# A change to a kernel

A Trainium2 kernel in raw Bass. Each change is traced through the code before it is run; then its result is given, and at the end why.

## The inputs

The reference program's inputs, by name, type and shape:

~~~text
dense_ctx: float32 [512, 16]
ids: int32 [512, 40]
tbl_0: float32 [12500, 32]
tbl_1: float32 [125000, 32]
tbl_2: float32 [1250, 32]
tbl_3: float32 [12500, 32]
tbl_4: float32 [125000, 32]
tbl_5: float32 [1250, 32]
tbl_6: float32 [12500, 32]
tbl_7: float32 [12500, 32]
tbl_8: float32 [12500, 32]
tbl_9: float32 [125000, 32]
tbl_10: float32 [125000, 32]
tbl_11: float32 [12500, 32]
tbl_12: float32 [12500, 32]
tbl_13: float32 [125000, 32]
tbl_14: float32 [1250, 32]
tbl_15: float32 [1250, 32]
tbl_16: float32 [1250, 32]
tbl_17: float32 [12500, 32]
tbl_18: float32 [1000, 32]
tbl_19: float32 [1000, 32]
tbl_20: float32 [1000, 32]
tbl_21: float32 [1000, 32]
tbl_22: float32 [12500, 32]
tbl_23: float32 [1250, 32]
tbl_24: float32 [12500, 32]
tbl_25: float32 [1000, 32]
tbl_26: float32 [1000, 32]
tbl_27: float32 [12500, 32]
tbl_28: float32 [1000, 32]
tbl_29: float32 [1000, 32]
tbl_30: float32 [1250, 32]
tbl_31: float32 [125000, 32]
tbl_32: float32 [12500, 32]
tbl_33: float32 [12500, 32]
tbl_34: float32 [12500, 32]
tbl_35: float32 [1250, 32]
tbl_36: float32 [1000, 32]
tbl_37: float32 [1250, 32]
tbl_38: float32 [1000, 32]
tbl_39: float32 [1000, 32]
W_top1: float32 [796, 512]
b_top1: float32 [512]
W_top2: float32 [512, 256]
b_top2: float32 [256]
W_top3: float32 [256, 1]
L0_rec_bilinear_matrices: float32 [780, 32, 32]
~~~

## The kernel

This version passes the check below.

~~~python
from contextlib import ExitStack
import numpy as np
import concourse.bass as bass
from concourse import mybir
F32 = mybir.dt.float32
F32R = mybir.dt.float32r
I32 = mybir.dt.int32
ALU = mybir.AluOpType
ACT = mybir.ActivationFunctionType
P = 128
H = P // 2
BATCH, FIELDS, DIM = 512, 40, 32
DENSE = 16
HID1, HID2 = 512, 256
BT = BATCH // P
CH = P // DIM
CHUNKS = FIELDS // CH
QUADS = CHUNKS * (CHUNKS + 1) // 2
QZ = DIM // CH
ZC = -(-QUADS // QZ)
NB1, NB2 = HID1 // P, HID2 // P
BLK = 2
PQ = CH * BLK
PIECES = -(-QUADS // PQ)
TCOLS = CH * DIM
QCOLS = CH * TCOLS
FIELD_ORDER = list(range(FIELDS))
GATHER_SLOTS, SPLIT_SLOTS, EMB_SLOTS = 3, 1, 2
PROD_SLOTS = 3
STACK_SLOTS = 2
RAW_SLOTS = 1
PART_SLOTS = 2
STEPS = 1 + CH // 2
LEAD = [0, 0, 0, 0, 0, 0, 0, 0, 1, 4]
assert QUADS % QZ != 0 and (QZ - 1) * CH == DIM - CH
def first_quad(c):
    return c * (c + 1) // 2
def steps_done(c, s):
    return STEPS * c + s + 1
def tiles_of(c, r):
    return min(CH, CH * c + CH - 1 - CH * r)
def walk():
    order = [("turn", 0)]
    for c in range(CHUNKS):
        for r in range(c + 1):
            if c + 1 < CHUNKS and r == c + 1 - LEAD[c + 1]:
                order.append(("turn", c + 1))
            order.append(("quad", c, r))
        if c + 1 < CHUNKS and LEAD[c + 1] == 0:
            order.append(("turn", c + 1))
    return order
def build(nc, ids, tables, m_raw, w1, b1, w2, b2, w3, dense_t, ident, sel_z, sel_dense, out):
    order = walk()
    with ExitStack() as ctx:
        def sb(name, shape, dt=F32):
            return ctx.enter_context(nc.sbuf_tensor(name, shape, dt))
        def sem(name):
            return ctx.enter_context(nc.semaphore(name))
        ids_sb = sb("ids_sb", [P, BT * FIELDS], I32)
        gathered = sb("gathered", [P, GATHER_SLOTS, BT, CH * DIM])
        split = sb("split", [P, SPLIT_SLOTS, BT, CH, 2, DIM], F32R)
        emb_t = sb("emb_t", [P, EMB_SLOTS, BATCH])
        x_stack = sb("x_stack", [P, FIELDS - 1, BATCH], F32R)
        raw = sb("raw", [P, RAW_SLOTS, BLK, QCOLS])
        m_hi = sb("m_hi", [P, PART_SLOTS, BLK, QCOLS], F32R)
        m_lo = sb("m_lo", [P, PART_SLOTS, BLK, QCOLS], F32R)
        m_stack = sb("m_stack", [P, STACK_SLOTS, BLK, CH, QCOLS], F32R)
        prod = sb("prod", [P, PROD_SLOTS, CH, BATCH])
        z_sb = sb("z_sb", [P, ZC, BATCH])
        w1_sb = sb("w1_sb", [P, ZC, HID1])
        w2_sb = sb("w2_sb", [P, NB1, HID2])
        w3_sb = sb("w3_sb", [P, NB2])
        b1_sb = sb("b1_sb", [P, NB1])
        b2_sb = sb("b2_sb", [P, NB2])
        dense_sb = sb("dense_sb", [P, BATCH])
        ident_sb = sb("ident_sb", [P, P])
        ident_r = sb("ident_r", [P, P], F32R)
        sel_z_sb = sb("sel_z_sb", [P, 2 * DIM - CH])
        sel_dense_sb = sb("sel_dense_sb", [P, CH, DIM])
        y_sb = sb("y_sb", [1, BATCH])
        h1_sb = prod[:, (QUADS - 3) % PROD_SLOTS, :, :]
        h2_sb = prod[:, (QUADS - 2) % PROD_SLOTS, 0:NB2, :]
        y_ps = [ctx.enter_context(nc.psum_tensor(f"y_ps{h}", [P, 2, BATCH], F32)) for h in range(2)]
        z_ps = ctx.enter_context(nc.psum_tensor("z_ps", [P, BATCH], F32))
        turn_ps = ctx.enter_context(nc.psum_tensor("turn_ps", [P, BATCH], F32))
        h1a_ps = ctx.enter_context(nc.psum_tensor("h1a_ps", [P, 2, BATCH], F32))
        h1_ps = [h1a_ps[:, 0, :], h1a_ps[:, 1, :], turn_ps[:, :], y_ps[1][:, 1, :]]
        h2_ps = [y_ps[0][:, 0, :], y_ps[0][:, 1, :]]
        ids_landed = sem("ids_landed")
        ident_landed = sem("ident_landed")
        sel_landed = sem("sel_landed")
        w1_landed = sem("w1_landed")
        tail_landed = sem("tail_landed")
        dense_zeroed = sem("dense_zeroed")
        dense_landed = sem("dense_landed")
        rows_landed = [sem(f"rows_landed{c}") for c in range(CHUNKS)]
        raw_landed = [sem(f"raw_landed{s}") for s in range(RAW_SLOTS)]
        stack_landed = [sem(f"stack_landed{s}") for s in range(STACK_SLOTS)]
        ident_rounded = sem("ident_rounded")
        rows_hi = sem("rows_hi")
        rows_lo = sem("rows_lo")
        m_hi_done = sem("m_hi_done")
        m_lo_done = sem("m_lo_done")
        turned = sem("turned")
        copied = sem("copied")
        y_ready = sem("y_ready")
        prod_ready = sem("prod_ready")
        quad_summed = sem("quad_summed")
        z_copied = sem("z_copied")
        h1_ready = sem("h1_ready")
        relu1_act, relu1_dve = sem("relu1_act"), sem("relu1_dve")
        h2_ready = sem("h2_ready")
        relu2_act, relu2_dve = sem("relu2_act"), sem("relu2_dve")
        logit_ready = sem("logit_ready")
        logit_copied = sem("logit_copied")
        out_written = sem("out_written")
        ROWS_INC = 16 * CH * BT
        STACK_INC = 16 * CH * 4
        block = ctx.enter_context(nc.Block())
        @block.sync
        def _(sp):
            def load_raw(k):
                sp.dma_start(raw[:, k % RAW_SLOTS, :, :], m_raw[:, BLK * k:BLK * k + BLK, :]).then_inc(raw_landed[k % RAW_SLOTS], 16)
            sp.dma_start(ids_sb[:, :], ids.rearrange("(t p) f -> p t f", p=P)).then_inc(ids_landed, 16)
            load_raw(0)
            sp.dma_start(ident_sb[:, :], ident).then_inc(ident_landed, 16)
            sp.dma_start(sel_z_sb[:, :], sel_z).then_inc(sel_landed, 16)
            sp.dma_start(sel_dense_sb[:, :, :], sel_dense).then_inc(sel_landed, 16)
            for k in range(PIECES):
                sp.wait_ge(m_lo_done, k + 1)
                if k + RAW_SLOTS < PIECES:
                    load_raw(k + RAW_SLOTS)
                if k >= STACK_SLOTS:
                    sp.wait_ge(y_ready, 2 * PQ * (k - STACK_SLOTS + 1))
                for s in range(CH):
                    src = slice(DIM * s, DIM * s + DIM)
                    for copy in range(4):
                        part = (m_hi, m_hi, m_lo, m_lo)[copy]
                        sp.dma_start(m_stack[DIM * copy:DIM * copy + DIM, k % STACK_SLOTS, :, s, :].bitcast(F32),
                                     part[src, k % PART_SLOTS, :, :].bitcast(F32)
                                     ).then_inc(stack_landed[k % STACK_SLOTS], 16)
                if k == 0:
                    sp.dma_start(w1_sb[:, :, :], w1.rearrange("(c p) n -> p c n", p=P)).then_inc(w1_landed, 16)
                    sp.wait_ge(dense_zeroed, 1)
                    for s in range(CH):
                        sp.dma_start(dense_sb[DIM * s:DIM * s + CH, :], dense_t[s]).then_inc(dense_landed, 16)
                    sp.dma_start(w2_sb[:, :, :], w2.rearrange("(c p) n -> p c n", p=P)).then_inc(tail_landed, 16)
                    sp.dma_start(w3_sb[:, :], w3).then_inc(tail_landed, 16)
                    sp.dma_start(b1_sb[:, :], b1).then_inc(tail_landed, 16)
                    sp.dma_start(b2_sb[:, :], b2).then_inc(tail_landed, 16)
            sp.wait_ge(logit_copied, 1)
            sp.dma_start(out.rearrange("(a b) o -> a (b o)", a=1), y_sb[:, :]).then_inc(out_written, 16)
            sp.wait_ge(out_written, 16)
        @block.gpsimd
        def _(pool):
            pool.memset(dense_sb[:, :], 0.0).then_inc(dense_zeroed, 1)
            pool.wait_ge(ids_landed, 16)
            for c in range(CHUNKS):
                if c >= GATHER_SLOTS:
                    pool.wait_ge(turned, steps_done(c - GATHER_SLOTS, 0))
                    pool.wait_ge(rows_lo, c - GATHER_SLOTS + 1)
                for j in range(CH):
                    f = FIELD_ORDER[CH * c + j]
                    for t in range(BT):
                        pool.indirect_dma_start(
                            out=gathered[:, c % GATHER_SLOTS, t, DIM * j:DIM * j + DIM], out_offset=None,
                            in_=tables[f][:, :],
                            in_offset=bass.IndirectOffsetOnAxis(
                                ap=ids_sb[:, FIELDS * t + f:FIELDS * t + f + 1], axis=0),
                        ).then_inc(rows_landed[c], 16)
        @block.scalar
        def _(act):
            act.wait_ge(ident_landed, 16)
            nc.scalar.copy(ident_r[:, :], ident_sb[:, :]).then_inc(ident_rounded, 1)
            def m_part(k):
                act.wait_ge(raw_landed[k % RAW_SLOTS], 16 * (k // RAW_SLOTS + 1))
                if k >= PART_SLOTS:
                    j = k - PART_SLOTS
                    act.wait_ge(stack_landed[j % STACK_SLOTS], STACK_INC * (j // STACK_SLOTS + 1))
                nc.scalar.copy(m_hi[:, k % PART_SLOTS, :, :], raw[:, k % RAW_SLOTS, :, :]).then_inc(m_hi_done, 1)
            def turn(c):
                act.wait_ge(rows_landed[c], ROWS_INC)
                if c >= SPLIT_SLOTS:
                    act.wait_ge(turned, STEPS * (c - SPLIT_SLOTS + 1))
                nc.scalar.copy(split[:, c % SPLIT_SLOTS, :, :, 0, :],
                               gathered[:, c % GATHER_SLOTS, :, :].rearrange("p t (j d) -> p t j d", d=DIM)
                               ).then_inc(rows_hi, 1)
                act.wait_ge(turned, steps_done(c, 0))
                if c >= EMB_SLOTS:
                    act.wait_ge(prod_ready, 2 * first_quad(c - EMB_SLOTS + 1))
                nc.scalar.copy(emb_t[:, c % EMB_SLOTS, :], turn_ps[:, :]).then_inc(copied, 1)
                for s in range(CH // 2):
                    act.wait_ge(turned, steps_done(c, 1 + s))
                    for j in range(2 * s, min(2 * s + 2, FIELDS - 1 - CH * c)):
                        parts = turn_ps[H * (j % 2):H * (j % 2) + H, :]
                        for copy in range(2):
                            last = nc.scalar.copy(x_stack[H * copy:H * copy + H, CH * c + j, :], parts)
                    last.then_inc(copied, 1)
            for k in range(STACK_SLOTS):
                m_part(k)
            m = 0
            for what in order:
                if what[0] == "turn":
                    turn(what[1])
                    continue
                if m % PQ == PQ - 1 and m // PQ + STACK_SLOTS < PIECES:
                    m_part(m // PQ + STACK_SLOTS)
                if m % QZ == 2 and m > QZ:
                    act.wait_ge(quad_summed, m - 2)
                    nc.scalar.copy(z_sb[:, m // QZ - 1, :], z_ps[:, :]).then_inc(z_copied, 1)
                m += 1
            act.wait_ge(quad_summed, QUADS)
            nc.scalar.copy(z_sb[:, ZC - 1, :], z_ps[:, :]).then_inc(z_copied, 1)
            act.wait_ge(tail_landed, 16 * 4)
            for n in range(0, NB1, 2):
                act.wait_ge(h1_ready, n + 1)
                nc.scalar.activation(h1_sb[:, n, :], h1_ps[n], ACT.Relu, bias=b1_sb[:, n:n + 1]).then_inc(relu1_act, 1)
            act.wait_ge(h2_ready, 1)
            nc.scalar.activation(h2_sb[:, 0, :], h2_ps[0], ACT.Relu, bias=b2_sb[:, 0:1]).then_inc(relu2_act, 1)
            act.wait_ge(logit_ready, 1)
            nc.scalar.copy(y_sb[:, :], z_ps[0:1, :]).then_inc(logit_copied, 1)
        @block.vector
        def _(dve):
            def m_part(k):
                dve.wait_ge(m_hi_done, k + 1)
                nc.vector.tensor_tensor(m_lo[:, k % PART_SLOTS, :, :], raw[:, k % RAW_SLOTS, :, :],
                                        m_hi[:, k % PART_SLOTS, :, :].bitcast(F32), ALU.subtract).then_inc(m_lo_done, 1)
            def turn(c):
                dve.wait_ge(rows_hi, c + 1)
                nc.vector.tensor_tensor(split[:, c % SPLIT_SLOTS, :, :, 1, :],
                                        gathered[:, c % GATHER_SLOTS, :, :].rearrange("p t (j d) -> p t j d", d=DIM),
                                        split[:, c % SPLIT_SLOTS, :, :, 0, :].bitcast(F32),
                                        ALU.subtract).then_inc(rows_lo, 1)
            for k in range(STACK_SLOTS):
                m_part(k)
            m = 0
            for what in order:
                if what[0] == "turn":
                    turn(what[1])
                    continue
                c, r = what[1:]
                if m % PQ == PQ - 1 and m // PQ + STACK_SLOTS < PIECES:
                    m_part(m // PQ + STACK_SLOTS)
                if r == 0:
                    dve.wait_ge(copied, steps_done(c, 0))
                for h in range(2):
                    n = min(2, tiles_of(c, r) - 2 * h)
                    if h == 0 and m >= PROD_SLOTS:
                        dve.wait_ge(quad_summed, m - PROD_SLOTS + 1)
                    dve.wait_ge(y_ready, 2 * m + h + 1)
                    nc.vector.tensor_tensor(prod[:, m % PROD_SLOTS, 2 * h:2 * h + n, :], y_ps[h][:, 0:n, :],
                                            emb_t[:, c % EMB_SLOTS:c % EMB_SLOTS + 1, :].broadcast_to([P, n, BATCH]),
                                            ALU.mult).then_inc(prod_ready, 1)
                m += 1
            dve.wait_ge(tail_landed, 16 * 4)
            for n in range(1, NB1, 2):
                dve.wait_ge(h1_ready, n + 1)
                nc.vector.tensor_scalar(h1_sb[:, n, :], h1_ps[n], b1_sb[:, n:n + 1], 0.0, ALU.add,
                                        ALU.max).then_inc(relu1_dve, 1)
            dve.wait_ge(h2_ready, 2)
            nc.vector.tensor_scalar(h2_sb[:, 1, :], h2_ps[1], b2_sb[:, 1:2], 0.0, ALU.add,
                                    ALU.max).then_inc(relu2_dve, 1)
        @block.tensor
        def _(pe):
            def turn_step(c, s):
                n = steps_done(c, s) - 1
                if n:
                    pe.wait_ge(copied, n)
                if s == 0:
                    pe.wait_ge(rows_landed[c], ROWS_INC)
                if s == 1:
                    pe.wait_ge(rows_lo, c + 1)
                for t in range(BT):
                    cols = turn_ps[:, P * t:P * t + P]
                    if s == 0:
                        mm = nc.tensor.matmul(cols, gathered[:, c % GATHER_SLOTS, t, :], ident_sb[:, :],
                                              start=True, stop=True)
                    else:
                        rows = split[:, c % SPLIT_SLOTS, t, 2 * s - 2:2 * s, :, :].rearrange("p j h d -> p (j h d)")
                        mm = nc.tensor.matmul(cols, rows, ident_r[:, :], start=True, stop=True)
                mm.then_inc(turned, 1)
            def turn(c):
                for s in range(STEPS):
                    turn_step(c, s)
            def bilinear(m, c, r, h):
                k = m // PQ
                if h == 0 and m % PQ == 0:
                    pe.wait_ge(stack_landed[k % STACK_SLOTS], STACK_INC * (k // STACK_SLOTS + 1))
                if h == 0 and r == c:
                    pe.wait_ge(copied, STEPS * (c + 1))
                if m:
                    pe.wait_ge(prod_ready, 2 * (m - 1) + h + 1)
                for t in range(2 * h, min(2 * h + 2, tiles_of(c, r))):
                    mm = nc.tensor.matmul(y_ps[h][:, t - 2 * h, :],
                                          m_stack[:, k % STACK_SLOTS, m % PQ // CH, m % CH, TCOLS * t:TCOLS * t + TCOLS],
                                          x_stack[:, CH * r + t, :], start=True, stop=True)
                mm.then_inc(y_ready, 1)
            def sum_quad(m, tiles):
                k = m % QZ
                if k == 0 and m:
                    pe.wait_ge(z_copied, m // QZ)
                if m == QZ * (ZC - 1):
                    pe.wait_ge(dense_landed, 16 * CH)
                    for q in range(CH):
                        nc.tensor.matmul(z_ps[DIM * q:DIM * q + DIM, :], sel_dense_sb[:, q, :], dense_sb[:, :],
                                         start=True, stop=False)
                pe.wait_ge(prod_ready, 2 * m + 2)
                for t in range(tiles):
                    first = m < QZ * (ZC - 1) and (k == 0 or (m == 1 and t == CH - 1))
                    last = k == QZ - 1 or m == QUADS - 1 or (m == QUADS - 2 and t == CH - 1)
                    mm = nc.tensor.matmul(z_ps[DIM * t:DIM * t + DIM, :],
                                          sel_z_sb[:, CH * (QZ - 1 - k):CH * (QZ - 1 - k) + DIM],
                                          prod[:, m % PROD_SLOTS, t, :], start=first,
                                          stop=last)
                mm.then_inc(quad_summed, 1)
            def hidden1(zc, n):
                pe.wait_ge(z_copied, zc + 1)
                mm = nc.tensor.matmul(h1_ps[n], w1_sb[:, zc, P * n:P * n + P], z_sb[:, zc, :],
                                      start=(zc == 0), stop=(zc == ZC - 1))
                if zc == ZC - 1:
                    mm.then_inc(h1_ready, 1)
            pe.wait_ge(ident_landed, 16)
            pe.wait_ge(ident_rounded, 1)
            last_turn = max(n for n, what in enumerate(order) if what[0] == "turn")
            todo2 = list(range(ZC - 1))
            m = 0
            unsummed = []
            pe.wait_ge(sel_landed, 32)
            for n, what in enumerate(order):
                if what[0] == "turn":
                    turn(what[1])
                    continue
                c, r = what[1:]
                bilinear(m, c, r, 0)
                if len(unsummed) == 2:
                    sum_quad(*unsummed.pop(0))
                bilinear(m, c, r, 1)
                unsummed.append((m, tiles_of(c, r)))
                if m % QZ == 3 and m > QZ:
                    if m // QZ == 1:
                        pe.wait_ge(w1_landed, 16)
                    hidden1(m // QZ - 1, 0)
                    hidden1(m // QZ - 1, 1)
                if n > last_turn and c == CHUNKS - 1 and todo2 and QZ * (todo2[0] + 1) + 2 < m:
                    if todo2[0] == 0:
                        pe.wait_ge(copied, STEPS * CHUNKS)
                    hidden1(todo2.pop(0), 2)
                m += 1
            pe.wait_ge(prod_ready, 2 * (QUADS - 1))
            sum_quad(*unsummed.pop(0))
            for zc in range(2):
                hidden1(zc, 3)
            sum_quad(*unsummed.pop(0))
            for zc in todo2:
                hidden1(zc, 2)
            for zc in range(2, ZC - 1):
                hidden1(zc, 3)
            for n in range(NB1):
                hidden1(ZC - 1, n)
            pe.wait_ge(tail_landed, 16 * 4)
            for k in range(NB1):
                pe.wait_ge((relu1_act, relu1_dve)[k % 2], k // 2 + 1)
                for n in range(NB2):
                    mm = nc.tensor.matmul(h2_ps[n], w2_sb[:, k, P * n:P * n + P], h1_sb[:, k, :],
                                          start=(k == 0), stop=(k == NB1 - 1))
                    if k == NB1 - 1:
                        mm.then_inc(h2_ready, 1)
            for n in range(NB2):
                pe.wait_ge((relu2_act, relu2_dve)[n], 1)
                mm = nc.tensor.matmul(z_ps[0:1, :], w3_sb[:, n:n + 1], h2_sb[:, n, :], start=(n == 0), stop=(n == NB2 - 1))
            mm.then_inc(logit_ready, 1)
def layouts(w_top1, dense_ctx, bilinear):
    pair = {}
    for i in range(FIELDS):
        for j in range(i + 1, FIELDS):
            pair[i, j] = len(pair)
    m_raw = np.zeros((CH, DIM, PIECES * BLK, CH, CH, DIM), bilinear.dtype)
    w1 = np.zeros((ZC * P, w_top1.shape[1]), w_top1.dtype)
    for c in range(CHUNKS):
        for j in range(CH):
            for i in range(CH * c + j):
                m, t = first_quad(c) + i // CH, i % CH
                a, b = FIELD_ORDER[i], FIELD_ORDER[CH * c + j]
                p = pair[min(a, b), max(a, b)]
                m_raw[m % CH, :, m // CH, t, j] = bilinear[p] if a < b else bilinear[p].T
                w1[P * (m // QZ) + DIM * t + CH * (m % QZ) + j] = w_top1[p]
    for f in range(DENSE):
        w1[P * (ZC - 1) + DIM * (f // CH) + DIM - CH + f % CH] = w_top1[len(pair) + f]
    dense_t = np.ascontiguousarray(dense_ctx.T.reshape(CH, CH, BATCH).transpose(1, 0, 2))
    return m_raw.reshape(P, PIECES * BLK, QCOLS), w1, dense_t
def selectors():
    sel_z = np.zeros((P, 2 * DIM - CH), np.float32)
    sel_dense = np.zeros((P, CH, DIM), np.float32)
    for p in range(P):
        sel_z[p, DIM - CH + p // DIM] = 1
    for q in range(CH):
        for s in range(CH):
            sel_dense[DIM * s + q, q, DIM - CH + s] = 1
    return np.eye(P, dtype=np.float32), sel_z, sel_dense
def kernel(**inputs):
    import concourse.bacc as _bacc
    from concourse.bass_utils import run_bass_kernel_spmd as _run
    given = {name: np.asarray(a) for name, a in inputs.items()}
    m_raw, w1, dense_t = layouts(given["W_top1"], given["dense_ctx"], given["L0_rec_bilinear_matrices"])
    ident, sel_z, sel_dense = selectors()
    laid = {"ids": given["ids"]}
    for f in range(FIELDS):
        laid[f"tbl_{f}"] = given[f"tbl_{f}"]
    laid["m_raw"] = m_raw
    laid["w1"] = w1
    laid["b1"] = given["b_top1"].reshape(NB1, P).T
    laid["w2"] = given["W_top2"]
    laid["b2"] = given["b_top2"].reshape(NB2, P).T
    laid["w3"] = given["W_top3"].reshape(NB2, P).T
    laid["dense_t"] = dense_t
    laid["ident"] = ident
    laid["sel_z"] = sel_z
    laid["sel_dense"] = sel_dense
    nc = _bacc.Bacc("TRN2", target_bir_lowering=False, num_devices=1)
    arrays, aps = {}, {}
    for name, a in laid.items():
        a = np.ascontiguousarray(a)
        arrays[f"in_{name}"] = a
        aps[name] = nc.dram_tensor(f"in_{name}", a.shape, mybir.dt.from_np(a.dtype), kind="ExternalInput").ap()
    out = nc.dram_tensor("out_0", (BATCH, 1), F32, kind="ExternalOutput").ap()
    build(nc, aps["ids"], [aps[f"tbl_{f}"] for f in range(FIELDS)], aps["m_raw"], aps["w1"], aps["b1"], aps["w2"],
          aps["b2"], aps["w3"], aps["dense_t"], aps["ident"], aps["sel_z"], aps["sel_dense"], out)
    r = _run(nc, [arrays], core_ids=[0])
    return r.results[0]["out_0"]
~~~

## The check

Each version is built for the chip and then run in the instruction-level simulator with its race detector on. The run must end, and the outputs must be finite and agree with the reference within bounds. A version can fail by a data race, a semaphore race, a deadlock, NaN or inf, wrong values, a read of memory that it has not written, or a refusal by the build. The simulator fills memory that was never written with NaN and refuses most reads of bytes that still belong to an earlier tile.

## Change 1, to the kernel above

~~~diff
--- before.py
+++ after.py
@@ -24,32 +24,55 @@
 PIECES = -(-QUADS // PQ)
 TCOLS = CH * DIM
 QCOLS = CH * TCOLS
-FIELD_ORDER = list(range(FIELDS))
-GATHER_SLOTS, SPLIT_SLOTS, EMB_SLOTS = 3, 1, 2
+SMALL = 1000
+LOOKED = [18, 19, 20, 21, 25, 26, 28, 29]
+FIELD_ORDER = LOOKED + [f for f in range(FIELDS) if f not in LOOKED]
+LC = len(LOOKED) // CH
+KT = -(-SMALL // P)
+ONEHOT_SLOTS = 8
+GATHER_SLOTS, EMB_SLOTS = 3, 2
 PROD_SLOTS = 3
 STACK_SLOTS = 2
 RAW_SLOTS = 1
 PART_SLOTS = 2
 STEPS = 1 + CH // 2
-LEAD = [0, 0, 0, 0, 0, 0, 0, 0, 1, 4]
+LEAD = {c: (0, [0] * STEPS) for c in range(LC, CHUNKS)}
+LEAD[CHUNKS - 2] = (2, [1, 1, 0])
+LEAD[CHUNKS - 1] = (6, [4, 3, 2])
+PARTIAL = 4
 assert QUADS % QZ != 0 and (QZ - 1) * CH == DIM - CH
 def first_quad(c):
     return c * (c + 1) // 2
 def steps_done(c, s):
-    return STEPS * c + s + 1
+    return c + 1 if c < LC else LC + STEPS * (c - LC) + s + 1
 def tiles_of(c, r):
     return min(CH, CH * c + CH - 1 - CH * r)
 def walk():
-    order = [("turn", 0)]
+    order, summed = [], 0
     for c in range(CHUNKS):
         for r in range(c + 1):
-            if c + 1 < CHUNKS and r == c + 1 - LEAD[c + 1]:
-                order.append(("turn", c + 1))
-            order.append(("quad", c, r))
-        if c + 1 < CHUNKS and LEAD[c + 1] == 0:
-            order.append(("turn", c + 1))
+            left = c + 1 - r
+            m = first_quad(c) + r
+            if LC <= c + 1 < CHUNKS:
+                split_at, steps_at = LEAD[c + 1]
+                if left == split_at:
+                    order.append(("split", c + 1))
+                order += [("turn", c + 1, s) for s in range(STEPS) if steps_at[s] == left]
+            order.append(("quad", m, c, r))
+            summed = max(summed, m - 1)
+            if m % PQ == PQ - 1 and m // PQ + STACK_SLOTS < PIECES:
+                order.append(("piece", m // PQ + STACK_SLOTS))
+            if m % QZ == 1 and m > QZ:
+                order.append(("z", m // QZ - 1))
+            if m % QZ == 2 and m > QZ:
+                order += [("hidden", m // QZ - 1, n) for n in range(2)]
+        if LC <= c + 1 < CHUNKS:
+            split_at, steps_at = LEAD[c + 1]
+            if split_at == 0:
+                order += [("flush",), ("split", c + 1)]
+            order += [("turn", c + 1, s) for s in range(STEPS) if steps_at[s] == 0]
     return order
-def build(nc, ids, tables, m_raw, w1, b1, w2, b2, w3, dense_t, ident, sel_z, sel_dense, out):
+def build(nc, ids, ids_rows, small, row_of, tables, m_raw, w1, b1, w2, b2, w3, dense_t, ident, sel_z, sel_dense, sel_emb, out):
     order = walk()
     with ExitStack() as ctx:
         def sb(name, shape, dt=F32):
@@ -58,7 +81,7 @@
             return ctx.enter_context(nc.semaphore(name))
         ids_sb = sb("ids_sb", [P, BT * FIELDS], I32)
         gathered = sb("gathered", [P, GATHER_SLOTS, BT, CH * DIM])
-        split = sb("split", [P, SPLIT_SLOTS, BT, CH, 2, DIM], F32R)
+        split = sb("split", [P, BT, CH, 2, DIM], F32R)
         emb_t = sb("emb_t", [P, EMB_SLOTS, BATCH])
         x_stack = sb("x_stack", [P, FIELDS - 1, BATCH], F32R)
         raw = sb("raw", [P, RAW_SLOTS, BLK, QCOLS])
@@ -77,7 +100,17 @@
         ident_r = sb("ident_r", [P, P], F32R)
         sel_z_sb = sb("sel_z_sb", [P, 2 * DIM - CH])
         sel_dense_sb = sb("sel_dense_sb", [P, CH, DIM])
-        y_sb = sb("y_sb", [1, BATCH])
+        row_of_sb = sb("row_of_sb", [P, KT])
+        sel_emb_sb = sb("sel_emb_sb", [P, 2 * P - DIM])
+        sel_emb_r = sb("sel_emb_r", [P, 2 * P - DIM], F32R)
+        y_sb = emb_t[0:1, CHUNKS % EMB_SLOTS, :]
+        looked_ids = prod[:, :, :, :].rearrange("p a b c -> p (a b c)")[:, 0:len(LOOKED) * BATCH].bitcast(I32)
+        small_sb = z_sb[:, :, :].rearrange("p a b -> p (a b)")[:, 0:len(LOOKED) * KT * DIM].rearrange(
+            "p (f k d) -> p f k d", f=len(LOOKED), k=KT)
+        parts_at, onehot_at = 4 * CH, 6 * CH
+        small_parts = x_stack[:, parts_at:onehot_at, :].rearrange("p a b -> p (a b)").rearrange(
+            "p (f k h d) -> p f k h d", f=len(LOOKED), k=KT, h=2)
+        onehot = x_stack[:, onehot_at:onehot_at + ONEHOT_SLOTS, :]
         h1_sb = prod[:, (QUADS - 3) % PROD_SLOTS, :, :]
         h2_sb = prod[:, (QUADS - 2) % PROD_SLOTS, 0:NB2, :]
         y_ps = [ctx.enter_context(nc.psum_tensor(f"y_ps{h}", [P, 2, BATCH], F32)) for h in range(2)]
@@ -86,6 +119,7 @@
         h1a_ps = ctx.enter_context(nc.psum_tensor("h1a_ps", [P, 2, BATCH], F32))
         h1_ps = [h1a_ps[:, 0, :], h1a_ps[:, 1, :], turn_ps[:, :], y_ps[1][:, 1, :]]
         h2_ps = [y_ps[0][:, 0, :], y_ps[0][:, 1, :]]
+        look_ps = [h1a_ps[:, 0, :], h1a_ps[:, 1, :], z_ps[:, :]]
         ids_landed = sem("ids_landed")
         ident_landed = sem("ident_landed")
         sel_landed = sem("sel_landed")
@@ -96,7 +130,14 @@
         rows_landed = [sem(f"rows_landed{c}") for c in range(CHUNKS)]
         raw_landed = [sem(f"raw_landed{s}") for s in range(RAW_SLOTS)]
         stack_landed = [sem(f"stack_landed{s}") for s in range(STACK_SLOTS)]
-        ident_rounded = sem("ident_rounded")
+        ids_rows_landed = [sem(f"ids_rows_landed{c}") for c in range(LC)]
+        small_landed = sem("small_landed")
+        row_of_landed = sem("row_of_landed")
+        consts_rounded = sem("consts_rounded")
+        small_hi, small_lo = sem("small_hi"), sem("small_lo")
+        onehot_ready = sem("onehot_ready")
+        onehot_used = sem("onehot_used")
+        looked_copied = sem("looked_copied")
         rows_hi = sem("rows_hi")
         rows_lo = sem("rows_lo")
         m_hi_done = sem("m_hi_done")
@@ -123,7 +164,13 @@
                 sp.dma_start(raw[:, k % RAW_SLOTS, :, :], m_raw[:, BLK * k:BLK * k + BLK, :]).then_inc(raw_landed[k % RAW_SLOTS], 16)
             sp.dma_start(ids_sb[:, :], ids.rearrange("(t p) f -> p t f", p=P)).then_inc(ids_landed, 16)
             load_raw(0)
+            sp.dma_start(row_of_sb[:, :], row_of).then_inc(row_of_landed, 16)
+            sp.dma_start(small_sb, small).then_inc(small_landed, 16)
+            for c in range(LC):
+                sp.dma_start(looked_ids[:, CH * BATCH * c:CH * BATCH * (c + 1)],
+                             ids_rows[c:c + 1, :].broadcast_to([P, CH * BATCH])).then_inc(ids_rows_landed[c], 16)
             sp.dma_start(ident_sb[:, :], ident).then_inc(ident_landed, 16)
+            sp.dma_start(sel_emb_sb[:, :], sel_emb).then_inc(ident_landed, 16)
             sp.dma_start(sel_z_sb[:, :], sel_z).then_inc(sel_landed, 16)
             sp.dma_start(sel_dense_sb[:, :, :], sel_dense).then_inc(sel_landed, 16)
             for k in range(PIECES):
@@ -149,16 +196,16 @@
                     sp.dma_start(b1_sb[:, :], b1).then_inc(tail_landed, 16)
                     sp.dma_start(b2_sb[:, :], b2).then_inc(tail_landed, 16)
             sp.wait_ge(logit_copied, 1)
-            sp.dma_start(out.rearrange("(a b) o -> a (b o)", a=1), y_sb[:, :]).then_inc(out_written, 16)
+            sp.dma_start(out.rearrange("(a b) o -> a (b o)", a=1), y_sb).then_inc(out_written, 16)
             sp.wait_ge(out_written, 16)
         @block.gpsimd
         def _(pool):
             pool.memset(dense_sb[:, :], 0.0).then_inc(dense_zeroed, 1)
             pool.wait_ge(ids_landed, 16)
-            for c in range(CHUNKS):
-                if c >= GATHER_SLOTS:
+            for c in range(LC, CHUNKS):
+                if c - LC >= GATHER_SLOTS:
                     pool.wait_ge(turned, steps_done(c - GATHER_SLOTS, 0))
-                    pool.wait_ge(rows_lo, c - GATHER_SLOTS + 1)
+                    pool.wait_ge(rows_lo, c - LC - GATHER_SLOTS + 1)
                 for j in range(CH):
                     f = FIELD_ORDER[CH * c + j]
                     for t in range(BT):
@@ -170,45 +217,58 @@
                         ).then_inc(rows_landed[c], 16)
         @block.scalar
         def _(act):
-            act.wait_ge(ident_landed, 16)
-            nc.scalar.copy(ident_r[:, :], ident_sb[:, :]).then_inc(ident_rounded, 1)
             def m_part(k):
                 act.wait_ge(raw_landed[k % RAW_SLOTS], 16 * (k // RAW_SLOTS + 1))
                 if k >= PART_SLOTS:
                     j = k - PART_SLOTS
                     act.wait_ge(stack_landed[j % STACK_SLOTS], STACK_INC * (j // STACK_SLOTS + 1))
                 nc.scalar.copy(m_hi[:, k % PART_SLOTS, :, :], raw[:, k % RAW_SLOTS, :, :]).then_inc(m_hi_done, 1)
-            def turn(c):
+            def split_rows(c):
                 act.wait_ge(rows_landed[c], ROWS_INC)
-                if c >= SPLIT_SLOTS:
-                    act.wait_ge(turned, STEPS * (c - SPLIT_SLOTS + 1))
-                nc.scalar.copy(split[:, c % SPLIT_SLOTS, :, :, 0, :],
+                if c > LC:
+                    act.wait_ge(turned, steps_done(c - 1, STEPS - 1))
+                nc.scalar.copy(split[:, :, :, 0, :],
                                gathered[:, c % GATHER_SLOTS, :, :].rearrange("p t (j d) -> p t j d", d=DIM)
                                ).then_inc(rows_hi, 1)
+            def copy_emb(c):
                 act.wait_ge(turned, steps_done(c, 0))
                 if c >= EMB_SLOTS:
                     act.wait_ge(prod_ready, 2 * first_quad(c - EMB_SLOTS + 1))
                 nc.scalar.copy(emb_t[:, c % EMB_SLOTS, :], turn_ps[:, :]).then_inc(copied, 1)
-                for s in range(CH // 2):
-                    act.wait_ge(turned, steps_done(c, 1 + s))
-                    for j in range(2 * s, min(2 * s + 2, FIELDS - 1 - CH * c)):
-                        parts = turn_ps[H * (j % 2):H * (j % 2) + H, :]
-                        for copy in range(2):
-                            last = nc.scalar.copy(x_stack[H * copy:H * copy + H, CH * c + j, :], parts)
+            def copy_stack(i, parts):
+                for copy in range(2):
+                    last = nc.scalar.copy(x_stack[H * copy:H * copy + H, i, :], parts)
+                return last
+            m_part(0)
+            act.wait_ge(small_landed, 16)
+            for f in range(len(LOOKED)):
+                nc.scalar.copy(small_parts[:, f, :, 0, :], small_sb[:, f, :, :]).then_inc(small_hi, 1)
+            act.wait_ge(ident_landed, 32)
+            nc.scalar.copy(ident_r[:, :], ident_sb[:, :]).then_inc(consts_rounded, 1)
+            nc.scalar.copy(sel_emb_r[:, :], sel_emb_sb[:, :]).then_inc(consts_rounded, 1)
+            m_part(1)
+            for c in range(LC):
+                for i in range(CH * c, CH * c + CH):
+                    act.wait_ge(onehot_used, KT * (i + 1))
+                    copy_stack(i, look_ps[i % len(look_ps)][0:H, :]).then_inc(looked_copied, 1)
+                copy_emb(c)
+            for what, *at in order:
+                if what == "split":
+                    split_rows(*at)
+                elif what == "turn":
+                    c, s = at
+                    if s == 0:
+                        copy_emb(c)
+                        continue
+                    act.wait_ge(turned, steps_done(c, s))
+                    for j in range(2 * s - 2, min(2 * s, FIELDS - 1 - CH * c)):
+                        last = copy_stack(CH * c + j, turn_ps[H * (j % 2):H * (j % 2) + H, :])
                     last.then_inc(copied, 1)
-            for k in range(STACK_SLOTS):
-                m_part(k)
-            m = 0
-            for what in order:
-                if what[0] == "turn":
-                    turn(what[1])
-                    continue
-                if m % PQ == PQ - 1 and m // PQ + STACK_SLOTS < PIECES:
-                    m_part(m // PQ + STACK_SLOTS)
-                if m % QZ == 2 and m > QZ:
-                    act.wait_ge(quad_summed, m - 2)
-                    nc.scalar.copy(z_sb[:, m // QZ - 1, :], z_ps[:, :]).then_inc(z_copied, 1)
-                m += 1
+                elif what == "piece":
+                    m_part(*at)
+                elif what == "z":
+                    act.wait_ge(quad_summed, QZ * (at[0] + 1))
+                    nc.scalar.copy(z_sb[:, at[0], :], z_ps[:, :]).then_inc(z_copied, 1)
             act.wait_ge(quad_summed, QUADS)
             nc.scalar.copy(z_sb[:, ZC - 1, :], z_ps[:, :]).then_inc(z_copied, 1)
             act.wait_ge(tail_landed, 16 * 4)
@@ -218,29 +278,42 @@
             act.wait_ge(h2_ready, 1)
             nc.scalar.activation(h2_sb[:, 0, :], h2_ps[0], ACT.Relu, bias=b2_sb[:, 0:1]).then_inc(relu2_act, 1)
             act.wait_ge(logit_ready, 1)
-            nc.scalar.copy(y_sb[:, :], z_ps[0:1, :]).then_inc(logit_copied, 1)
+            nc.scalar.copy(y_sb, z_ps[0:1, :]).then_inc(logit_copied, 1)
         @block.vector
         def _(dve):
             def m_part(k):
                 dve.wait_ge(m_hi_done, k + 1)
                 nc.vector.tensor_tensor(m_lo[:, k % PART_SLOTS, :, :], raw[:, k % RAW_SLOTS, :, :],
                                         m_hi[:, k % PART_SLOTS, :, :].bitcast(F32), ALU.subtract).then_inc(m_lo_done, 1)
-            def turn(c):
-                dve.wait_ge(rows_hi, c + 1)
-                nc.vector.tensor_tensor(split[:, c % SPLIT_SLOTS, :, :, 1, :],
+            def split_rows(c):
+                dve.wait_ge(rows_hi, c - LC + 1)
+                nc.vector.tensor_tensor(split[:, :, :, 1, :],
                                         gathered[:, c % GATHER_SLOTS, :, :].rearrange("p t (j d) -> p t j d", d=DIM),
-                                        split[:, c % SPLIT_SLOTS, :, :, 0, :].bitcast(F32),
-                                        ALU.subtract).then_inc(rows_lo, 1)
-            for k in range(STACK_SLOTS):
-                m_part(k)
-            m = 0
-            for what in order:
-                if what[0] == "turn":
-                    turn(what[1])
+                                        split[:, :, :, 0, :].bitcast(F32), ALU.subtract).then_inc(rows_lo, 1)
+            m_part(0)
+            dve.wait_ge(row_of_landed, 16)
+            for f in range(len(LOOKED)):
+                dve.wait_ge(small_hi, f + 1)
+                nc.vector.tensor_tensor(small_parts[:, f, :, 1, :], small_sb[:, f, :, :],
+                                        small_parts[:, f, :, 0, :].bitcast(F32), ALU.subtract).then_inc(small_lo, 1)
+                if f % CH == 0:
+                    dve.wait_ge(ids_rows_landed[f // CH], 16)
+                for k in range(KT):
+                    n = KT * f + k
+                    if n >= ONEHOT_SLOTS:
+                        dve.wait_ge(onehot_used, n - ONEHOT_SLOTS + 1)
+                    nc.vector.tensor_scalar(onehot[:, n % ONEHOT_SLOTS, :], looked_ids[:, BATCH * f:BATCH * (f + 1)],
+                                            row_of_sb[:, k:k + 1], None, ALU.is_equal).then_inc(onehot_ready, 1)
+                if f == 0:
+                    m_part(1)
+            for what, *at in order:
+                if what == "split":
+                    split_rows(*at)
+                elif what == "piece":
+                    m_part(*at)
+                if what != "quad":
                     continue
-                c, r = what[1:]
-                if m % PQ == PQ - 1 and m // PQ + STACK_SLOTS < PIECES:
-                    m_part(m // PQ + STACK_SLOTS)
+                m, c, r = at
                 if r == 0:
                     dve.wait_ge(copied, steps_done(c, 0))
                 for h in range(2):
@@ -251,7 +324,6 @@
                     nc.vector.tensor_tensor(prod[:, m % PROD_SLOTS, 2 * h:2 * h + n, :], y_ps[h][:, 0:n, :],
                                             emb_t[:, c % EMB_SLOTS:c % EMB_SLOTS + 1, :].broadcast_to([P, n, BATCH]),
                                             ALU.mult).then_inc(prod_ready, 1)
-                m += 1
             dve.wait_ge(tail_landed, 16 * 4)
             for n in range(1, NB1, 2):
                 dve.wait_ge(h1_ready, n + 1)
@@ -269,25 +341,41 @@
                 if s == 0:
                     pe.wait_ge(rows_landed[c], ROWS_INC)
                 if s == 1:
-                    pe.wait_ge(rows_lo, c + 1)
+                    pe.wait_ge(rows_lo, c - LC + 1)
                 for t in range(BT):
                     cols = turn_ps[:, P * t:P * t + P]
                     if s == 0:
                         mm = nc.tensor.matmul(cols, gathered[:, c % GATHER_SLOTS, t, :], ident_sb[:, :],
                                               start=True, stop=True)
                     else:
-                        rows = split[:, c % SPLIT_SLOTS, t, 2 * s - 2:2 * s, :, :].rearrange("p j h d -> p (j h d)")
+                        rows = split[:, t, 2 * s - 2:2 * s, :, :].rearrange("p j h d -> p (j h d)")
                         mm = nc.tensor.matmul(cols, rows, ident_r[:, :], start=True, stop=True)
                 mm.then_inc(turned, 1)
-            def turn(c):
-                for s in range(STEPS):
-                    turn_step(c, s)
+            def look_up(i):
+                if i >= len(look_ps):
+                    pe.wait_ge(looked_copied, i - len(look_ps) + 1)
+                pe.wait_ge(small_lo, i + 1)
+                for k in range(KT):
+                    n = KT * i + k
+                    pe.wait_ge(onehot_ready, n + 1)
+                    mm = nc.tensor.matmul(look_ps[i % len(look_ps)][0:H, :],
+                                          small_parts[:, i, k, :, :].rearrange("p h d -> p (h d)"),
+                                          onehot[:, n % ONEHOT_SLOTS, :], start=(k == 0), stop=(k == KT - 1))
+                    mm.then_inc(onehot_used, 1)
+            def turn_looked(c):
+                pe.wait_ge(looked_copied, CH * (c + 1))
+                if c:
+                    pe.wait_ge(copied, c)
+                for j in range(CH):
+                    mm = nc.tensor.matmul(turn_ps[:, :], sel_emb_r[:, DIM * (CH - 1 - j):DIM * (CH - 1 - j) + P],
+                                          x_stack[:, CH * c + j, :], start=(j == 0), stop=(j == CH - 1))
+                mm.then_inc(turned, 1)
             def bilinear(m, c, r, h):
                 k = m // PQ
                 if h == 0 and m % PQ == 0:
                     pe.wait_ge(stack_landed[k % STACK_SLOTS], STACK_INC * (k // STACK_SLOTS + 1))
                 if h == 0 and r == c:
-                    pe.wait_ge(copied, STEPS * (c + 1))
+                    pe.wait_ge(copied, steps_done(c, STEPS - 1))
                 if m:
                     pe.wait_ge(prod_ready, 2 * (m - 1) + h + 1)
                 for t in range(2 * h, min(2 * h + 2, tiles_of(c, r))):
@@ -319,33 +407,38 @@
                                       start=(zc == 0), stop=(zc == ZC - 1))
                 if zc == ZC - 1:
                     mm.then_inc(h1_ready, 1)
-            pe.wait_ge(ident_landed, 16)
-            pe.wait_ge(ident_rounded, 1)
+            pe.wait_ge(ident_landed, 32)
+            pe.wait_ge(consts_rounded, 2)
+            for c in range(LC):
+                for i in range(CH * c, CH * c + CH):
+                    look_up(i)
+                turn_looked(c)
             last_turn = max(n for n, what in enumerate(order) if what[0] == "turn")
             todo2 = list(range(ZC - 1))
-            m = 0
             unsummed = []
             pe.wait_ge(sel_landed, 32)
-            for n, what in enumerate(order):
-                if what[0] == "turn":
-                    turn(what[1])
+            for n, (what, *at) in enumerate(order):
+                if what == "turn":
+                    turn_step(*at)
+                elif what == "flush":
+                    while unsummed:
+                        sum_quad(*unsummed.pop(0))
+                elif what == "hidden":
+                    if at == [0, 0]:
+                        pe.wait_ge(w1_landed, 16)
+                    hidden1(*at)
+                if what != "quad":
                     continue
-                c, r = what[1:]
+                m, c, r = at
                 bilinear(m, c, r, 0)
                 if len(unsummed) == 2:
                     sum_quad(*unsummed.pop(0))
                 bilinear(m, c, r, 1)
                 unsummed.append((m, tiles_of(c, r)))
-                if m % QZ == 3 and m > QZ:
-                    if m // QZ == 1:
-                        pe.wait_ge(w1_landed, 16)
-                    hidden1(m // QZ - 1, 0)
-                    hidden1(m // QZ - 1, 1)
                 if n > last_turn and c == CHUNKS - 1 and todo2 and QZ * (todo2[0] + 1) + 2 < m:
                     if todo2[0] == 0:
-                        pe.wait_ge(copied, STEPS * CHUNKS)
+                        pe.wait_ge(copied, steps_done(CHUNKS - 1, STEPS - 1))
                     hidden1(todo2.pop(0), 2)
-                m += 1
             pe.wait_ge(prod_ready, 2 * (QUADS - 1))
             sum_quad(*unsummed.pop(0))
             for zc in range(2):
@@ -388,6 +481,11 @@
         w1[P * (ZC - 1) + DIM * (f // CH) + DIM - CH + f % CH] = w_top1[len(pair) + f]
     dense_t = np.ascontiguousarray(dense_ctx.T.reshape(CH, CH, BATCH).transpose(1, 0, 2))
     return m_raw.reshape(P, PIECES * BLK, QCOLS), w1, dense_t
+def small_tables(tables):
+    small = np.zeros((P * KT, len(tables), DIM), tables[0].dtype)
+    for n, table in enumerate(tables):
+        small[:SMALL, n] = table
+    return small.reshape(P, KT, len(tables), DIM).transpose(0, 2, 1, 3)
 def selectors():
     sel_z = np.zeros((P, 2 * DIM - CH), np.float32)
     sel_dense = np.zeros((P, CH, DIM), np.float32)
@@ -396,15 +494,20 @@
     for q in range(CH):
         for s in range(CH):
             sel_dense[DIM * s + q, q, DIM - CH + s] = 1
-    return np.eye(P, dtype=np.float32), sel_z, sel_dense
+    sel_emb = np.zeros((P, 2 * P - DIM), np.float32)
+    for p in range(H):
+        sel_emb[p, P - DIM + p % DIM] = 1
+    row_of = np.arange(P * KT, dtype=np.float32).reshape(P, KT)
+    return np.eye(P, dtype=np.float32), sel_z, sel_dense, sel_emb, row_of
 def kernel(**inputs):
     import concourse.bacc as _bacc
     from concourse.bass_utils import run_bass_kernel_spmd as _run
     given = {name: np.asarray(a) for name, a in inputs.items()}
     m_raw, w1, dense_t = layouts(given["W_top1"], given["dense_ctx"], given["L0_rec_bilinear_matrices"])
-    ident, sel_z, sel_dense = selectors()
-    laid = {"ids": given["ids"]}
-    for f in range(FIELDS):
+    ident, sel_z, sel_dense, sel_emb, row_of = selectors()
+    laid = {"ids": given["ids"], "ids_rows": given["ids"].T[LOOKED].reshape(LC, CH * BATCH)}
+    laid["small"] = small_tables([given[f"tbl_{f}"] for f in LOOKED])
+    for f in FIELD_ORDER[len(LOOKED):]:
         laid[f"tbl_{f}"] = given[f"tbl_{f}"]
     laid["m_raw"] = m_raw
     laid["w1"] = w1
@@ -416,6 +519,8 @@
     laid["ident"] = ident
     laid["sel_z"] = sel_z
     laid["sel_dense"] = sel_dense
+    laid["sel_emb"] = sel_emb
+    laid["row_of"] = row_of
     nc = _bacc.Bacc("TRN2", target_bir_lowering=False, num_devices=1)
     arrays, aps = {}, {}
     for name, a in laid.items():
@@ -423,7 +528,8 @@
         arrays[f"in_{name}"] = a
         aps[name] = nc.dram_tensor(f"in_{name}", a.shape, mybir.dt.from_np(a.dtype), kind="ExternalInput").ap()
     out = nc.dram_tensor("out_0", (BATCH, 1), F32, kind="ExternalOutput").ap()
-    build(nc, aps["ids"], [aps[f"tbl_{f}"] for f in range(FIELDS)], aps["m_raw"], aps["w1"], aps["b1"], aps["w2"],
-          aps["b2"], aps["w3"], aps["dense_t"], aps["ident"], aps["sel_z"], aps["sel_dense"], out)
+    build(nc, aps["ids"], aps["ids_rows"], aps["small"], aps["row_of"],
+          {f: aps[f"tbl_{f}"] for f in FIELD_ORDER[len(LOOKED):]}, aps["m_raw"], aps["w1"], aps["b1"], aps["w2"],
+          aps["b2"], aps["w3"], aps["dense_t"], aps["ident"], aps["sel_z"], aps["sel_dense"], aps["sel_emb"], out)
     r = _run(nc, [arrays], core_ids=[0])
     return r.results[0]["out_0"]
~~~

### Trace

1. Hunks in order.
- Constants: `LOOKED` (8 fields) goes first in `FIELD_ORDER`; LC=2, KT=8, `ONEHOT_SLOTS`=8; `LEAD` becomes a split position plus one position per step; `steps_done` counts 1 for chunks 0 and 1, then 3 each.
- `walk` emits split, turn, quad, piece, z, hidden and flush items.
- Buffers: `split` loses its slot axis. New: `row_of_sb`, `sel_emb_sb`, `sel_emb_r`. Aliases: `y_sb` on `emb_t`, `looked_ids` on `prod`, `small_sb` on `z_sb`, `small_parts` and `onehot` on `x_stack`, `look_ps` on `h1a_ps` and `z_ps`.
- New semaphores; `ident_rounded` becomes `consts_rounded`.
- SP: DMAs for `row_of`, `small`, the id rows and `sel_emb`.
- Pool: gathers chunks 2 to 9 only.
- ACT, DVE, PE: a look-up prologue, then the walk items.
- Host: `small_tables`, `sel_emb`, `row_of`, arguments.

2. Space and shapes. `y_sb` gave 2048 bytes per partition; the new tensors take 32 + 896 + 896 = 1824. In bytes the total is 640 + 6144 + 4096 + 4096 + 79872 + 4096 + 8192 + 8192 + 32768 + 24576 + 14336 + 14336 + 4096 + 32 + 2048 + 1024 + 240 + 512 + 1824 = 211120, against about 212,800 usable. Padding of small tensors adds under 100. It fits. Alias sizes: `looked_ids` 4096 of 6144 words; `small_sb` 2048 of 3584; `small_parts` 8·8·2·32 = 4096, exactly entries 16 to 23; `onehot` is entries 24 to 31 of 39.

3. Is the look-up right in value? `row_of[p,k]` = 8p+k, and `small.reshape(P, KT, ...)` puts row 8p+k at (p,k), padding zeroed by `np.zeros`. `ALU.is_equal` compares int32 ids with an fp32 pointer scalar; the Trainium skill says integers convert to fp32, exact below 2^24, so ids under 1000 compare exactly. The product over k=0..7 (start at 0, stop at 7) gives hi in rows 0–31 and lo in 32–63. `copy_stack` copies rows 0–63 to both halves, the same hi, lo, hi, lo order as the turned chunks. Each looked table has 1000 rows, as the inputs list prints.

4. `turn_looked`: `sel_emb[p, 96 + p % 32] = 1` for p<64, and the slice begins at 32(3-j), so the one falls in column 32j + p%32. Rows 64–127 are zero, so the duplicate is not added. The result is hi+lo per field, four fields in one bank, accumulated with start at j=0. Slices run from 96 to 224 at most, inside 224. Good.

5. The `onehot` ring. n=0..7 need no wait; n=8 waits `onehot_used` 1; n=63 waits 56. PE waits `onehot_ready, n + 1` and each matmul increments `onehot_used`. `look_ps`: i=3 waits `looked_copied` 1, i=7 waits 5, so the bank's previous reader i-3 is done. ACT waits `KT * (i + 1)`, all eight matmuls. No PSUM collision here.

6. Does the prologue lock? DVE does `m_part(0)`, then f=0 (small_hi 1, eight one-hots), then `m_part(1)` on `m_hi_done` 2. ACT does `m_part(0)`, eight hi copies, two constants, then `m_part(1)` on `raw_landed` 32. SP's `load_raw(1)` follows `m_lo_done` 1, already given by DVE. PE needs `ident_landed` 32 and `consts_rounded` 2, both before ACT's `m_part(1)`. `turn_looked(0)` needs four copies; ACT's `copy_emb(0)` needs turned 1. `turn_looked(1)` waits copied 1. It all advances.

7. Are aliases overwritten too early? `prod` slot 0 is first written after `y_ready` 1, which PE issues after consuming all 64 `onehot_ready`, hence all reads of `looked_ids`. `z_sb[:,0]` is written after `quad_summed` 8, behind PE's `small_lo` 8, which covers both readers of `small_sb`. Entries 16–31 of `x_stack` are written by `copy_stack` after turned of chunks 4 to 7, later in PE order than every look-up; the Trainium skill's tensor page has matmuls complete in program order. `z_ps` gets quad 0 only after `looked_copied` 8 in `turn_looked(1)`; `h1a_ps` later still.

8. Counts. Turned and copied: chunk 2 has 3,4,5; chunk 9 ends at 26. `turn_step(2,0)` waits copied 2; ACT produces exactly `steps_done`. `copy_emb(2)` waits prod_ready 2. Gather for c=5 waits turned 3 and `rows_lo` 1, chunk 2's values, and slot 5%3=2 matches. `split` is rewritten after turned of `steps_done(c-1, 2)`, and DVE follows `rows_hi`.

9. Can a flush hang? It sums pending quads at chunk ends c=1..6, m = 2, 5, 9, 14, 20, 27. The suspect is a pending quad with k==0, which waits `z_copied`. At m=9 the pending ones are 8 and 9; `sum_quad(8)` waits `z_copied` 1, and the item `("z", 0)` is appended right after quad 9, before the flush. Its wait, `quad_summed` 8, is met by quad 7 summed inside quad 9. None of the others holds a multiple of 8 whose z item has yet to come.

10. After flushes the lag refills: after 14, quad 15 is summed at 17, and z 1 (after quad 17) waits 16. After 20, quad 23 is summed at 25; after 27, quad 31 at 33; later 39 at 41, 47 at 49. Each meets its z item. DVE's wait for quad m needs m-3 summed, done by m-1. The last two pending, 53 and 54, serve the two pops.

11. Early turns. Chunk 8: split before quad (7,6), steps 0 and 1 before (7,7), step 2 after it. Chunk 9: split before (8,3), steps before (8,5), (8,6), (8,7). Split 9 waits turned of (8,2), earlier. `copy_emb(9)` waits prod_ready 72, chunk 7's end, earlier. Every wait looks back in the common order. `hidden1(...,2)` reuses `turn_ps` after copied 26.

12. Pieces: m=7 now runs `m_part(2)` after its quad on DVE; SP's k=2 waits y_ready 16, and quad 16 needs it eight quads later. ACT's wait on `stack_landed` still guards the part slots. `y_sb` is `emb_t` slot 0, last read in chunk 8, written after `logit_ready`.

13. Operands: `onehot`, `small_parts` and `sel_emb_r` are all written as F32R by ACT or DVE, and SBUF inputs of DVE start at partition 0. Reordered fields transpose through `if a < b else bilinear[p].T`, and w1 uses the sorted pair.

14. Nothing stays open but the builder checks. The riskiest access is the z_ps and `z_sb` reuse around the flush at m=9; `order.append(("z", m // QZ - 1))` ahead of the flush closes it. The forecast is a pass.

Verdict before the run: it passes the check (chance of passing: 85 in 100).

### Result

The version passed the check.

## Why change 1 passed

A near version failed with a semaphore race:

~~~text
SemaphoreRace: DVE (I-833) waits for semaphore $128 onehot_used >= 1, which can be met by PE (I-1278) (incremented it to 1) and also by PE (I-1293) (incremented it to 8): on hardware the wait may pass after either.
~~~

From that version to this one:

~~~diff
--- before.py
+++ after.py
@@ -138,5 +138,4 @@
         onehot_ready = sem("onehot_ready")
         onehot_used = sem("onehot_used")
-        looked_up = sem("looked_up")
         looked_copied = sem("looked_copied")
         rows_hi = sem("rows_hi")
@@ -251,5 +250,5 @@
             for c in range(LC):
                 for i in range(CH * c, CH * c + CH):
-                    act.wait_ge(looked_up, i + 1)
+                    act.wait_ge(onehot_used, KT * (i + 1))
                     copy_stack(i, look_ps[i % len(look_ps)][0:H, :]).then_inc(looked_copied, 1)
                 copy_emb(c)
@@ -363,8 +362,5 @@
                                           small_parts[:, i, k, :, :].rearrange("p h d -> p (h d)"),
                                           onehot[:, n % ONEHOT_SLOTS, :], start=(k == 0), stop=(k == KT - 1))
-                    if k < KT - 1:
-                        mm.then_inc(onehot_used, 1)
-                mm.then_inc(looked_up, 1)
-                nc.tensor.sem_inc(onehot_used, 1)
+                    mm.then_inc(onehot_used, 1)
             def turn_looked(c):
                 pe.wait_ge(looked_copied, CH * (c + 1))
~~~

The change could most easily break at the one-hot ring. DVE refills a slot after `dve.wait_ge(onehot_used, n - ONEHOT_SLOTS + 1)`, so the count must mean that this many matmuls have finished. Here every increment of `onehot_used` is attached to its matmul, `mm.then_inc(onehot_used, 1)`. The TensorE page states that matmuls complete in program order, so value 1 can only mean that matmul 0 has read slot 0.

The near version attached the increment only under `if k < KT - 1` and raised the eighth with a bare `nc.tensor.sem_inc(onehot_used, 1)`. The message names the pair: DVE (I-833), waiting for >= 1, can be met by PE (I-1278), which took it to 1, and by PE (I-1293), which took it to 8. I-1293 is the bare increment: seven attached increments come before it, so it is the one that reaches 8.

The deciding rule is in the PSUM page: a semaphore operation is a sequencer instruction, which waits only for earlier instructions to be dispatched, while an increment on an engine instruction fires on its completion. The bare increment could therefore come first, and DVE could overwrite `onehot[:, 0, :]` before matmul 0 has read it. That effect on a chip is not run. The message and the page agree.

The trace in hindsight. The forecast was right. Step 5 decided it: it recounted the ring (n=8 waits 1, n=63 waits 56) and saw that "each matmul increments `onehot_used`". It did not say why those increments are ordered; only step 7 gave program-order completion, for another use. The closing step named the `z_ps` reuse as riskiest instead.

Step 12 is false in "quad 16 needs it eight quads later": quad 16 comes nine after quad 7, with eight quads between.

The pass settles the doubt left in step 14, builder checks, for this check only.

To carry over. When a change adds a ring released by a PE count, check that every increment of that semaphore sits on the matmul that reads the slot or is otherwise ordered after that matmul's completion, because a separate `sem_inc` on the same queue does not wait for the matmuls before it to complete.
